# Decoder layer with self-attention, cross-attention and a routed mixture of experts

A Trainium2 kernel in raw Bass, and a series of changes to it. Each change is traced through the code, then its result is given.

The kernel runs three phases over 4096 tokens: attention with routing, a mixture-of-experts phase, and a final sum. Each engine has its own block of instructions, and semaphores with explicit counts order the hand-overs of SBUF and PSUM buffers between engines within a phase. During cross-attention the routing bits of four successive tokens are packed into one key, and the expert phase unpacks the keys into a list of up to 96 tokens per expert. For each of 64 experts GpSimd gathers rows, the tensor engine computes gate, up and down products, and the weighted rows are scattered with accumulation into two DRAM sums; a shared expert fills banks `P[0:6]` before the routed ones use them. The final phase adds the overflow product and both sums to `X` and stores `out`.

## The inputs

The reference program's inputs, by name, type and shape:

~~~text
x: float32 [64, 64, 256]
ctx_512: float32 [64, 64, 64]
L0_attn_Wq: float32 [16, 256, 16]
L0_attn_bq: float32 [16, 16]
L0_attn_Wk: float32 [4, 256, 16]
L0_attn_bk: float32 [4, 16]
L0_attn_Wv: float32 [4, 256, 16]
L0_attn_bv: float32 [4, 16]
L0_xattn_Wc: float32 [256, 256]
L0_xattn_bc: float32 [256]
L0_ffn_gate_weight: float32 [64, 256]
L0_ffn_Wg: float32 [64, 176, 256]
L0_ffn_Wu: float32 [64, 176, 256]
L0_ffn_Wd: float32 [64, 256, 176]
L0_ffn_Sg: float32 [352, 256]
L0_ffn_Su: float32 [352, 256]
L0_ffn_Sd: float32 [256, 352]
~~~

## The kernel

This version passes the check below. Parts that the changes do not touch are left out, as marked.

~~~python
import concourse.bass as bass
from concourse import mybir
from contextlib import ExitStack
F32 = mybir.dt.float32
BF16 = mybir.dt.bfloat16
I32 = mybir.dt.int32
U32 = mybir.dt.uint32
ALU = mybir.AluOpType
ACT = mybir.ActivationFunctionType
AX = mybir.AxisListType
B, S, E = 64, 64, 256
H, G, D = 16, 4, 16
NT = B * S // 128
GT = 4
NG = NT // GT
GB = 2 * GT
TOK = 128 * GT
HH = H // 2
HQ = H // 4
ZROW = (B * S + 96) * E // (128 * NG)
NZ = 262
FIRST, LAST = -12, 2 * NT + 10
VW = D + 1
SCALE = 0.25
EPS = 1e-5
MASKED = -1e30
NR = 3
NE, M = 64, 176
MH = M // 2
MS = 352
NGRP, TOPG, TOPK = 8, 3, 6
CAP = 96
EB = 8
NOKEY = float(2 ** 20)
BT = 4
NB = NT * 128 // BT // 2
GBL = TOK // BT
UNIT = 2 ** BT
ROUND = float(3 * 2 ** (22 + BT))
def due(value):
    return not isinstance(value, int) or value > 0
def ready(eng, value):
    return value if isinstance(value, int) else eng.to_reg(value)
def first(i):
    return isinstance(i, int) and i == 0
def before(i):
    return None if first(i) else i - 1
def unrolled(body, n):
    for i in range(n):
        body(i, i < n - 1)
# ... lines 51 to 57 left out
    def __init__(self, uses):
        self.uses = uses
        self.at = {name: j for j, (name, _) in enumerate(uses)}
    def bank(self, name):
        return self.at[name] % NR
    def filled(self, name):
        return self.at[name] + 1
    def saved(self, name):
        j = self.at[name]
        who = self.uses[j][1]
        return who, sum(w == who for _, w in self.uses[:j + 1])
    def emptied(self, name):
        j = self.at[name] - NR
        return self.saved(self.uses[j][0]) if j >= 0 else None
def pair_of(j):
    r, c, m = j // 4, j // 2 % 2, j % 2
    return 4 * c + 2 * r + m
def key_rows(g):
    h = (g - NG) // (NG // 2)
    return slice(NE * h, NE * (h + 1))
def weight_rows(g):
    h = 1 - (g - NG) // (NG // 2)
    return slice(NE * h, NE * (h + 1))
def half_blocks(g):
    i = (g - NG) % (NG // 2)
    return slice(GBL * i, GBL * (i + 1))
def half_cols(g):
    i = (g - NG) % (NG // 2)
    return slice(TOK * i, TOK * (i + 1))
def is_self(g):
    return 0 <= g < NG
def is_cross(g):
    return NG <= g < 2 * NG
def crossed(m):
    return NT <= m < 2 * NT
def routed(g):
    return NG <= g < 2 * NG
# ... lines 95 to 132 left out
def attention_phase(nc, ctx, mem, w):
    def sem(name):
        return ctx.enter_context(nc.semaphore(f"a_{name}"))
# ... lines 136 to 193 left out
    KDMA = 16 * H
    def bank(name):
        return banks[ring.bank(name)]
    def saved(name):
        who, count = ring.saved(name)
        return saver[who], count
    def emptied(name):
        who, count = ring.emptied(name)
        return saver[who], count
    with nc.Block() as block:
# ... lines 204 to 217 left out
            def zero_rows(q):
                for y in w["sums"]:
                    sp.dma_start(y.rearrange("r e -> (r e)").rearrange("(q p a b) -> q p a b", q=NG, p=128, b=NZ)[q],
                                 zeros[:, 0:NZ].unsqueeze(1).to_broadcast([128, ZROW // NZ, NZ])).then_inc(s_zd, 16)
            def late_inputs():
                sp.dma_start(w["wc_sb"][:], w["wc"].rearrange("(c p) n -> p c n", p=128)).then_inc(s_ctx, 16)
                sp.dma_start(w["bc_sb"][:], w["bc"].partition_broadcast(128)).then_inc(s_ctx, 16)
                sp.dma_start(gate[:], w["gate"].rearrange("(c p) n -> p c n", p=128)).then_inc(s_ctx, 16)
# ... lines 226 to 234 left out
            def store_rows(g):
                sp.wait_ge(s_xn, GT * (g - NG + 1))
                sp.dma_start(rows[g - NG, :, :, 0:E], xhT[:, g % 2].rearrange("p c (a e) -> p (c a) e", e=E)).then_inc(s_row[g % 2], 16)
            def store_weights(g):
                sp.wait_ge(s_wa, g - NG + 1)
                sp.dma_start(rows[g - NG, :, :, E:E + NE], wa[:, g % 2, :, weight_rows(g)]).then_inc(s_wst[g % 2], 16)
# ... lines 241 to 268 left out
        def _(pe):
            def empty_bank(name):
                if ring.emptied(name):
                    pe.wait_ge(*emptied(name))
                return bank(name)
# ... lines 274 to 300 left out
            def queries(g, c):
                project((f"Q{c}", g), lambda e: w["wq_sb"][:, e, 128 * c:128 * (c + 1)], g)
# ... lines 303 to 395 left out
            def weights_t(g):
                out = empty_bank(("WP", g))
                if g == NG:
                    pe.wait_ge(s_pk, 1 + BT)
                pe.wait_ge(s_te, 5 * (g - NG + 1))
                for t in range(GT):
                    last = nc.tensor.matmul(out[NE:128, 128 // BT * t:128 // BT * (t + 1)],
                                            wa[:, g % 2, t, key_rows(g)], pack[:], start=True, stop=True)
                last.then_inc(s_packed, 1)
                pe.wait_ge(s_wa, g - NG + 1)
                for t in range(GT):
                    last = nc.tensor.transpose(out[0:NE, 128 * t:128 * (t + 1)], wa[:, g % 2, t, weight_rows(g)], ident[:])
                last.then_inc(s_fill, 1)
# ... lines 409 to 506 left out
            def out_t(m):
                name = ("OT", m)
                act.wait_ge(s_fill, ring.filled(name))
                nc.scalar.copy(oT[:, m % 2].rearrange("p c q -> p (c q)"), bank(name)[:, 0:E]).then_inc(s_act, 1)
# ... lines 511 to 540 left out
            def logit_exp(g):
                act.wait_ge(*saved(("LT", g)))
                nc.scalar.activation(lg[:], lg[:], ACT.Exp).then_inc(s_ex, 1)
            def weights_t(g):
                name = ("WP", g)
                act.wait_ge(s_fill, ring.filled(name))
                nc.scalar.copy(mem["wt"][weight_rows(g), half_cols(g)], bank(name)[0:NE, :]).then_inc(s_wk, 1)
            def exp(m):
                act.wait_ge(s_sub, m + 1)
                nc.scalar.activation(E_[:, m % 2, :], E_[:, m % 2, :], ACT.Exp).then_inc(s_exp, 1)
# ... lines 551 to 754 left out
        def _(pool):
# ... lines 756 to 768 left out
            def route_deviation(g):
# ... lines 770 to 776 left out
                pool.wait_ge(s_rpw, 2 * i + 1)
                nc.gpsimd.tensor_tensor(rnmr[:, k, :], rmv[:, k, :, 0], rrstd[:, k, :], ALU.mult).then_inc(s_rpw, 1)
                pool.wait_ge(s_rpw, 2 * i + 2)
                nc.gpsimd.tensor_scalar(rnmr[:, k, :], rnmr[:, k, :], -1.0, None, ALU.mult).then_inc(s_rrs, 1)
            def keep(g):
                i = g - NG
                pool.wait_ge(s_gm, 5 * (i + 1))
                nc.gpsimd.tensor_tensor(tmp[:].rearrange("p t (g e) -> p (t g) e", e=NE // NGRP),
                                        lg[:].rearrange("p t (g e) -> p (t g) e", e=NE // NGRP),
                                        gm[:].unsqueeze(2).to_broadcast([128, GT * NGRP, NE // NGRP]),
                                        ALU.mult).then_inc(s_kept, 1)
                pool.wait_ge(s_kept, i + 1)
                nc.gpsimd.tensor_tensor(sc[:], tmp[:], r4[:].unsqueeze(2).to_broadcast([128, GT, NE]),
                                        ALU.mult).then_inc(s_scaled, 1)
            def weigh(g):
                i = g - NG
                pool.wait_ge(s_scaled, i + 1)
                pool.wait_ge(s_te, 5 * (i + 1))
                if i >= 2:
                    pool.wait_ge(s_wst[g % 2], 16 * (i // 2))
                nc.gpsimd.tensor_tensor(wa[:, g % 2, :, weight_rows(g)], sc[:], wa[:, g % 2, :, key_rows(g)],
                                        ALU.mult).then_inc(s_wa, 1)
            def residual(m):
                pool.wait_ge(s_att, m + 1)
                nc.gpsimd.tensor_tensor(X[:, m, :], X[:, m, :], att[:, m % 2, :], ALU.add).then_inc(s_res, 1)
            def bias(g):
                i = g - NG
# ... lines 804 to 809 left out
            def values(g):
# ... lines 811 to 813 left out
                for h in range(2):
                    nc.gpsimd.tensor_scalar(vbd[:, g % 2, :, :, h, 0:D],
                                            w["ctx2"][:, i % 2].rearrange("p b (g d) -> p b g d", d=D),
                                            mem["halfmask"][:, h:h + 1], None, ALU.mult).then_inc(s_vb, 1)
            nc.gpsimd.memset(kbd[1][:], 0.0).then_inc(s_clr, 1)
            pool.wait_ge(s_clr, 1)
# ... lines 820 to 824 left out
            def pack_matrix():
                nc.gpsimd.memset(pack[:], 0.0).then_inc(s_pk, 1)
                for i in range(BT):
                    pool.wait_ge(s_pk, i + 1)
                    nc.gpsimd.affine_select(out=pack[:], in_=pack[:], compare_op=ALU.not_equal,
                                            fill=float(2 ** (BT - 1 - i)), base=-i, pattern=[[-BT, 128 // BT]],
                                            channel_multiplier=1).then_inc(s_pk, 1)
            for m in range(FIRST, LAST):
                if m == 8:
# ... lines 834 to 850 left out
GE = 5
def late_pieces():
    out = []
    for g in range(GE, NG):
        out += [("U", g, u) for u in range(6)] + [("D", g, t) for t in range(GT)]
    return out
def moe_phase(nc, ctx, mem, w):
    def sem(name):
        return ctx.enter_context(nc.semaphore(f"m_{name}"))
# ... lines 860 to 862 left out
    xg, xT, sil, hid, wcol, own, lastone, lastrow = (
        mem[k] for k in ("xg", "xT", "sil", "hid", "wcol", "own", "lastone", "lastrow"))
    P = mem["banks"]
    sgu, sd, wgu, wd = w["sgu_sb"], w["sd_sb"], w["wgu_sb"], w["wd_sb"]
    s_w = w["s_w"]
    MC = [(0, 128), (128, 128), (256, MS - 256)]
    XP, GP, DP = P[0:2], P[2:4], P[4:6]
    LATE = late_pieces()
    LU = {(g, u): k for k, (kind, g, u) in enumerate(LATE) if kind == "U"}
    LD = {(g, t): k for k, (kind, g, t) in enumerate(LATE) if kind == "D"}
    AHEAD = 8
    def at_slot(e):
        k = AHEAD + e // 2
        return k if e % 2 == 0 and k < len(LATE) else None
# ... lines 877 to 910 left out
    s_esil = sem("expert_silu")
    s_h = sem("expert_hidden")
    s_d = sem("expert_down")
    s_o = sem("weighted")
    s_s = [sem(f"added{k}") for k in range(2)]
    s_l = [sem(f"last_stored{j}") for j in range(EB)]
    def late_drained(k):
        kind, g, n = LATE[k]
        i = g - GE
        if kind == "D":
            return s_ladd, GT * i + n + 1
        return (s_lsil if n % 2 == 0 else s_lhid), 3 * i + n // 2 + 1
    with nc.Block() as block:
        @block.sync
        def _(sp):
            def store_last(e):
                sp.wait_ge(s_o, e + 1)
                sp.dma_start(w["lasts"][e:e + 1, :], outs[CAP - 1:CAP, e % EB, :]).then_inc(s_l[e % EB], 16)
            sp.dma_start(sgu[:], w["sgu"].rearrange("(c p) n -> p c n", p=128)).then_inc(s_in, 16)
            sp.dma_start(sd[:, 0:2, :], w["sd"][0:256].rearrange("(c p) n -> p c n", p=128)).then_inc(s_in, 16)
            sp.dma_start(sd[0:MS - 256, 2, :], w["sd"][256:MS]).then_inc(s_in, 16)
            for j in range(EB):
                sp.dma_start(wgu[:, j, :], w["wgu"][j]).then_inc(s_w[j], 16)
                sp.dma_start(wd[:, j, :], w["wd"][j]).then_inc(s_w[j], 16)
            for e in range(NE):
                if e + EB < NE:
                    sp.wait_ge(s_gu, e + 1)
                    sp.dma_start(wgu[:, e % EB, :], w["wgu"][e + EB]).then_inc(s_w[e % EB], 16)
                    sp.wait_ge(s_d, e + 1)
                    sp.dma_start(wd[:, e % EB, :], w["wd"][e + EB]).then_inc(s_w[e % EB], 16)
                if e >= 1:
                    store_last(e - 1)
            store_last(NE - 1)
            for j in range(EB):
                sp.wait_ge(s_l[j], 16 * (NE // EB))
        @block.tensor
        def _(pe):
            def up(g, u, out):
                c, k = u // 2, u % 2
                m0, m = MC[c]
# ... lines 951 to 959 left out
            def early_up(g):
                for u in range(6):
                    if g >= 1:
                        pe.wait_ge(s_sil, 6 * (g - 1) + u + 1)
                    up(g, u, P[u]).then_inc(s_up, 1)
            def early_down(g):
                for b in range(2):
                    if g >= 1:
                        pe.wait_ge(s_sh, 2 * (g - 1) + b + 1)
                    pe.wait_ge(s_hid, 3 * (g + 1))
                    down(2 * b, P[6 + b][:, 0:E])
                    down(2 * b + 1, P[6 + b][:, E:2 * E]).then_inc(s_dn, 1)
            def late(k):
                kind, g, n = LATE[k]
                out = P[6 + k % 2]
                if k < 2:
                    pe.wait_ge(s_sh, 2 * (GE - 1) + k + 1)
                else:
                    pe.wait_ge(*late_drained(k - 2))
                if kind == "U":
                    up(g, n, out).then_inc(s_late, 1)
                else:
                    pe.wait_ge(s_lhid, 3 * (g - GE + 1))
                    down(n, out[:, 0:E]).then_inc(s_late, 1)
            def rows_t(e):
# ... lines 985 to 988 left out
                for c in range(2):
                    last = nc.tensor.transpose(XP[e % 2][0:128, CAP * c:CAP * (c + 1)],
                                               xg[:, j, 128 * c:128 * (c + 1)], ident[0:CAP, 0:CAP])
                last.then_inc(s_x, 1)
            def gate_up(e):
                j = e % EB
                pe.wait_ge(s_w[j], 32 * (e // EB + 1))
                pe.wait_ge(s_xe, e + 1)
                if e >= 2:
                    pe.wait_ge(s_h, e - 1)
                for u in range(4):
                    for c in range(2):
                        last = nc.tensor.matmul(GP[e % 2][0:MH, CAP * u:CAP * (u + 1)],
                                                wgu[:, j, 4 * MH * c + MH * u:4 * MH * c + MH * (u + 1)],
                                                xT[:, e % 2, c, :], start=c == 0, stop=c == 1)
                last.then_inc(s_gu, 1)
            def expert_down(e):
                j = e % EB
                pe.wait_ge(s_h, e + 1)
                if e >= 2:
                    pe.wait_ge(s_o, e - 1)
                for u in range(2):
                    last = nc.tensor.matmul(DP[e % 2][0:CAP, 0:E], hid[:, e % 2, u, :],
                                            wd[:, j, E * u:E * (u + 1)], start=u == 0, stop=u == 1)
                last.then_inc(s_d, 1)
            pe.wait_ge(s_in, 48)
            early_up(0)
            for g in range(1, GE):
                early_up(g)
                early_down(g - 1)
            pe.wait_ge(s_sil, 6 * (GE - 1) + 1)
            pe.wait_ge(s_tok, 7)
            nc.tensor.transpose(P[0][0:CAP, 0:NE], tokf[NE:128, :], ident[NE:128, NE:128]).then_inc(s_tt, 1)
            early_down(GE - 1)
            for k in range(AHEAD):
                late(k)
            for e in range(NE + 2):
                if at_slot(e) is not None:
# ... lines 1027 to 1034 left out
        def _(act):
            def gate(g):
                for c, (m0, m) in enumerate(MC):
                    act.wait_ge(s_up, 6 * g + 2 * c + 1)
                    if g >= 1:
                        act.wait_ge(s_hid, 3 * (g - 1) + c + 1)
                    nc.scalar.activation(sg[0:m, c, :], P[2 * c][0:m, :], ACT.Silu).then_inc(s_sil, 1)
                    act.wait_ge(s_up, 6 * g + 2 * c + 2)
                    nc.scalar.copy(su[0:m, c, :], P[2 * c + 1][0:m, :]).then_inc(s_sil, 1)
            def save_down(g):
                for b in range(2):
                    act.wait_ge(s_dn, 2 * g + b + 1)
                    if g >= 1:
                        act.wait_ge(s_add, g)
                    nc.scalar.copy(sh[:, 2 * b:2 * b + 2, :].rearrange("p t e -> p (t e)"), P[6 + b][:]).then_inc(s_sh, 1)
            def late_silu(k):
                kind, g, n = LATE[k]
                if kind == "U" and n % 2 == 0:
                    c, m = n // 2, MC[n // 2][1]
                    act.wait_ge(s_late, k + 1)
                    if g == GE:
                        act.wait_ge(s_hid, 3 * GE)
                    else:
                        act.wait_ge(s_lhid, 3 * (g - GE - 1) + c + 1)
                    nc.scalar.activation(sg[0:m, c, :], P[6 + k % 2][0:m, :], ACT.Silu).then_inc(s_lsil, 1)
            def save(e):
                act.wait_ge(s_x, e + 1)
                if e >= 2:
                    act.wait_ge(s_gu, e - 1)
                nc.scalar.copy(xT[:, e % 2].rearrange("p c s -> p (c s)"), XP[e % 2][:, 0:2 * CAP]).then_inc(s_xe, 1)
            def silu(e):
                act.wait_ge(s_gu, e + 1)
                if e >= 2:
                    act.wait_ge(s_h, e - 1)
                nc.scalar.activation(sil[:, e % 2], GP[e % 2][0:MH, 0:2 * CAP], ACT.Silu).then_inc(s_esil, 1)
            gate(0)
            for g in range(1, GE):
                gate(g)
                save_down(g - 1)
            save_down(GE - 1)
            for k in range(AHEAD):
                late_silu(k)
            for e in range(NE + 1):
                if at_slot(e) is not None:
                    late_silu(at_slot(e))
                if e < NE:
                    save(e)
                if e >= 1:
                    silu(e - 1)
        @block.gpsimd
        def _(pool):
            def hidden(g):
                for c, (m0, m) in enumerate(MC):
                    pool.wait_ge(s_sil, 6 * g + 2 * c + 2)
                    if g >= 1:
                        pool.wait_ge(s_dn, 2 * g)
                    nc.gpsimd.tensor_tensor(hT[0:m, c, :], sg[0:m, c, :], su[0:m, c, :], ALU.mult).then_inc(s_hid, 1)
            def add(g):
                pool.wait_ge(s_sh, 2 * (g + 1))
                nc.gpsimd.tensor_tensor(X[:, GT * g:GT * (g + 1), :], X[:, GT * g:GT * (g + 1), :], sh[:],
                                        ALU.add).then_inc(s_add, 1)
            def last_token():
                rows = slice(0, 128)
                pool.wait_ge(s_min, 4)
                pool.wait_ge(s_slot, 2)
                v = lastk[rows, 0:1]
                base, left = lastk[rows, 1:2], lastk[rows, 2:3]
                nc.gpsimd.tensor_scalar(base, v, -(UNIT - 1) / 2, ROUND, ALU.add, ALU.add).then_inc(s_bit, 1)
                pool.wait_ge(s_bit, 1)
                nc.gpsimd.tensor_scalar(base, base, -ROUND, None, ALU.add).then_inc(s_bit, 1)
                pool.wait_ge(s_bit, 2)
                nc.gpsimd.tensor_tensor(left, v, base, ALU.subtract).then_inc(s_bit, 1)
                nc.gpsimd.tensor_scalar(off[rows, :], off[rows, :], base, None, ALU.subtract).then_inc(s_bit, 1)
                for i in range(BT):
                    bit = float(2 ** (BT - 1 - i))
                    pool.wait_ge(s_bit, 4 + 2 * i)
                    nc.gpsimd.tensor_scalar(bits[rows, i:i + 1], left, bit, bit, ALU.is_ge, ALU.mult).then_inc(s_bit, 1)
                    pool.wait_ge(s_bit, 5 + 2 * i)
                    nc.gpsimd.tensor_tensor(left, left, bits[rows, i:i + 1], ALU.subtract).then_inc(s_bit, 1)
                pool.wait_ge(s_bit, 4 + 2 * BT)
                nc.gpsimd.tensor_scalar(bits[rows, :], bits[rows, :], 0.0, None, ALU.is_gt).then_inc(s_bit, 1)
                pool.wait_ge(s_bit, 5 + 2 * BT)
                nc.gpsimd.tensor_tensor(off[rows, :], off[rows, :], bits[rows, :], ALU.mult).then_inc(s_bit, 1)
                pool.wait_ge(s_bit, 6 + 2 * BT)
                nc.gpsimd.tensor_scalar(bits[rows, :], bits[rows, :], 0.0, -NOKEY, ALU.is_equal, ALU.mult).then_inc(s_bit, 1)
                pool.wait_ge(s_bit, 7 + 2 * BT)
                nc.gpsimd.tensor_tensor(off[rows, :], off[rows, :], bits[rows, :], ALU.add).then_inc(s_bit, 1)
            def gather(e):
                j = e % EB
                if e >= EB:
                    pool.wait_ge(s_x, e - EB + 1)
                    pool.wait_ge(s_wc, e - EB + 1)
                pool.indirect_dma_start(xg[:, j, :], None, w["rows"],
                                        bass.IndirectOffsetOnAxis(ap=tokens[:, e:e + 1], axis=0)).then_inc(s_g[j], 16)
            def scatter(e):
                pool.wait_ge(s_o, e + 1)
                if e >= 2:
                    pool.wait_ge(s_s[e % 2], 16 * (e // 2))
                pool.indirect_dma_start(w["sums"][e % 2],
                                        bass.IndirectOffsetOnAxis(ap=targets[:, e:e + 1], axis=0),
                                        outs[:, e % EB, :], None, compute_op=ALU.add).then_inc(s_s[e % 2], 16)
            nc.gpsimd.iota(slot[:], pattern=[[UNIT, CAP]], base=0, channel_multiplier=0,
                           allow_small_or_imprecise_dtypes=True).then_inc(s_slot, 1)
            nc.gpsimd.iota(off[:], pattern=[[UNIT, BT]], base=0, channel_multiplier=0,
                           allow_small_or_imprecise_dtypes=True).then_inc(s_slot, 1)
            nc.gpsimd.memset(own[:], 1.0).then_inc(s_one, 1)
            nc.gpsimd.memset(lastone[:], 0.0).then_inc(s_one, 1)
            nc.gpsimd.memset(lastrow[:], 0.0).then_inc(s_one, 1)
            pool.wait_ge(s_one, 3)
            for m, fill in ((own, 0.0), (lastone, 1.0), (lastrow, float(NT * 128 + CAP - 1))):
                nc.gpsimd.affine_select(out=m[:], in_=m[:], compare_op=ALU.not_equal, fill=fill, base=-(CAP - 1),
                                        pattern=[[0, 1]], channel_multiplier=1).then_inc(s_one, 1)
            hidden(0)
            nc.gpsimd.tensor_scalar(nz[:], key[:], 0.0, NOKEY, ALU.is_equal, ALU.mult).then_inc(s_nz, 1)
            pool.wait_ge(s_nz, 1)
            nc.gpsimd.tensor_tensor(nz[:], nz[:], key[:], ALU.add).then_inc(s_nz, 1)
            hidden(1)
            nc.gpsimd.iota(tk[:], pattern=[[-UNIT, NT * 64]], base=NT * 128 * UNIT, channel_multiplier=0,
                           allow_small_or_imprecise_dtypes=True).then_inc(s_tk, 1)
            add(0)
            hidden(2)
            add(1)
            last_token()
            for g in range(3, GE):
                hidden(g)
                add(g - 1)
            pool.wait_ge(s_list, 1)
            for e in range(EB):
                gather(e)
            add(GE - 1)
# ... lines 1165 to 1175 left out
        def _(dve):
            def late_drain(k):
                kind, g, n = LATE[k]
                out = P[6 + k % 2]
                if kind == "U" and n % 2 == 1:
                    c, m = n // 2, MC[n // 2][1]
                    dve.wait_ge(s_late, k + 1)
                    dve.wait_ge(s_lsil, 3 * (g - GE) + c + 1)
                    nc.vector.tensor_tensor(hT[0:m, c, :], sg[0:m, c, :], out[0:m, :], ALU.mult).then_inc(s_lhid, 1)
                elif kind == "D":
                    x = X[:, GT * g + n, :]
                    dve.wait_ge(s_late, k + 1)
                    nc.vector.tensor_tensor(x, out[:, 0:E], x, ALU.add).then_inc(s_ladd, 1)
            def weights(e):
                j = e % EB
                dve.wait_ge(s_g[j], 16 * (e // EB + 1))
                nc.vector.tensor_scalar(wcol[:, j:j + 1], xg[:, j, E + e:E + e + 1], own[:], lastone[:],
                                        ALU.mult, ALU.add).then_inc(s_wc, 1)
            def hidden(e):
                dve.wait_ge(s_esil, e + 1)
                if e >= 2:
                    dve.wait_ge(s_d, e - 1)
                nc.vector.tensor_tensor(hid[:, e % 2].rearrange("p u s -> p (u s)"), sil[:, e % 2],
                                        GP[e % 2][0:MH, 2 * CAP:4 * CAP], ALU.mult).then_inc(s_h, 1)
            def weigh(e):
                j = e % EB
                dve.wait_ge(s_d, e + 1)
                dve.wait_ge(s_wc, e + 1)
                if e >= EB:
                    dve.wait_ge(s_s[e % 2], 16 * ((e - EB) // 2 + 1))
                    dve.wait_ge(s_l[j], 16 * (e // EB))
                nc.vector.tensor_scalar(outs[:, j, :], DP[e % 2][0:CAP, 0:E], wcol[:, j:j + 1], None,
                                        ALU.mult).then_inc(s_o, 1)
            rounds = CAP // 8
            for r in range(rounds):
# ... lines 1211 to 1217 left out
            dve.wait_ge(s_nz, 2)
            nc.vector.tensor_reduce(lastk[:, 3:4], nz[:], AX.X, ALU.min).then_inc(s_min, 1)
            dve.wait_ge(s_top1, rounds)
            nc.vector.tensor_scalar(low[:], top1[:], -(UNIT - 1) / 2, ROUND, ALU.add, ALU.add).then_inc(s_unp, 1)
            dve.wait_ge(s_unp, 1)
            nc.vector.tensor_scalar(low[:], low[:], -ROUND, None, ALU.add).then_inc(s_unp, 1)
            dve.wait_ge(s_min, 1)
            nc.vector.tensor_copy(lastk[NE:128, 4:5], lastk[0:NE, 3:4]).then_inc(s_min, 1)
            nc.vector.tensor_copy(lastk[0:NE, 4:5], lastk[NE:128, 3:4]).then_inc(s_min, 1)
            dve.wait_ge(s_unp, 2)
            nc.vector.tensor_tensor(left[:], top1[:], low[:], ALU.subtract).then_inc(s_unp, 1)
            dve.wait_ge(s_min, 3)
            nc.vector.tensor_tensor(lastk[:, 0:1], lastk[:, 3:4], lastk[:, 4:5], ALU.min).then_inc(s_min, 1)
            for i in range(BT):
                bit = float(2 ** (BT - 1 - i))
                dve.wait_ge(s_unp, 3 * i + 3)
                nc.vector.tensor_scalar(cand[:, i, :], left[:], bit, None, ALU.is_ge).then_inc(s_unp, 1)
                dve.wait_ge(s_unp, 3 * i + 4)
                nc.vector.scalar_tensor_tensor(out=left[:], in0=cand[:, i, :], scalar=-bit, in1=left[:],
                                               op0=ALU.mult, op1=ALU.add).then_inc(s_unp, 1)
                nc.vector.scalar_tensor_tensor(out=cand[:, i, :], in0=low[:], scalar=float(UNIT * i), in1=cand[:, i, :],
                                               op0=ALU.subtract, op1=ALU.mult).then_inc(s_unp, 1)
            dve.wait_ge(s_unp, 3 * BT + 3)
            every = cand[:].rearrange("p i s -> p (i s)")
            for r in range(rounds):
# ... lines 1243 to 1260 left out
            nc.vector.tensor_scalar(thr[0:NE, :], top[NE:128, CAP - 2:CAP - 1], float(UNIT * NT * 64), None,
                                    ALU.add).then_inc(s_thr, 1)
            dve.wait_ge(s_bit, 8 + 2 * BT)
            nc.vector.tensor_reduce(lastk[NE:128, 2:3], off[NE:128, :], AX.X, ALU.max).then_inc(s_tok, 1)
            nc.vector.tensor_scalar(mark[NE:128, :], top[NE:128, :], 0.0, None, ALU.is_equal).then_inc(s_tok, 1)
            dve.wait_ge(s_tok, 1)
            nc.vector.tensor_scalar(lastk[NE:128, 5:6], lastk[NE:128, 2:3], float(-UNIT * NT * 128),
                                    NOKEY + UNIT * (CAP - 1), ALU.is_lt, ALU.mult).then_inc(s_tok, 1)
            dve.wait_ge(s_tok, 2)
            dve.wait_ge(s_slot, 1)
            nc.vector.tensor_tensor(mark[NE:128, :], mark[NE:128, :], slot[NE:128, :], ALU.mult).then_inc(s_tok, 1)
            dve.wait_ge(s_tok, 3)
            nc.vector.tensor_tensor(lastk[NE:128, 2:3], lastk[NE:128, 2:3], lastk[NE:128, 5:6],
                                    ALU.add).then_inc(s_tok, 1)
            dve.wait_ge(s_tok, 4)
            nc.vector.scalar_tensor_tensor(out=mark[NE:128, :], in0=top[NE:128, :], scalar=-1.0,
                                           in1=mark[NE:128, :], op0=ALU.mult, op1=ALU.add).then_inc(s_tok, 1)
            dve.wait_ge(s_tok, 6)
            nc.vector.tensor_scalar(tokf[NE:128, 0:CAP - 1], mark[NE:128, 0:CAP - 1], 1.0 / UNIT, float(NT * 128),
                                    ALU.mult, ALU.add)
            nc.vector.tensor_scalar(tokf[NE:128, CAP - 1:CAP], lastk[NE:128, 2:3], 1.0 / UNIT, float(NT * 128),
                                    ALU.mult, ALU.add).then_inc(s_tok, 1)
            dve.wait_ge(s_tt, 1)
            nc.vector.tensor_copy(tokens[:], P[0][0:CAP, 0:NE]).then_inc(s_list, 1)
            dve.wait_ge(s_one, 6)
            nc.vector.tensor_scalar(targets[:], P[0][0:CAP, 0:NE], own[:], lastrow[:], ALU.mult,
                                    ALU.add).then_inc(s_list, 1)
            dve.wait_ge(s_thr, 2)
            dve.wait_ge(s_tk, 1)
            nc.vector.scalar_tensor_tensor(out=wt[:], in0=tk[:], scalar=thr[:], in1=wt[:], op0=ALU.is_lt,
                                           op1=ALU.mult).then_inc(s_over, 1)
# ... lines 1292 to 1302 left out
def final_phase(nc, ctx, mem, w):
    def sem(name):
        return ctx.enter_context(nc.semaphore(f"f_{name}"))
    X, wt, lastsb, y0, y1 = (mem[k] for k in ("X", "wt", "lastsb", "y0", "y1"))
    P = mem["banks"]
# ... lines 1308 to 1318 left out
        def _(sp):
            for h in range(2):
                sp.dma_start(lastsb[NE * h:NE * (h + 1), :], w["lasts"]).then_inc(s_last, 16)
            for g in range(NG):
                sp.dma_start(y0[:, GT * g:GT * (g + 1), :], sums[0][g]).then_inc(s_y[g], 16)
                sp.dma_start(y1[:, GT * g:GT * (g + 1), :], sums[1][g]).then_inc(s_y[g], 16)
        @block.scalar
        def _(act):
            for g in range(NG):
                act.wait_ge(s_x, g + 1)
                act.dma_start(out[g], X[:, GT * g:GT * (g + 1), :]).then_inc(s_out, 16)
            act.wait_ge(s_out, 16 * NG)
        @block.tensor
        def _(pe):
            pe.wait_ge(s_last, 32)
            for b in range(2 * NG):
                if b >= 8:
                    pe.wait_ge(s_xo, b - 7)
                for t in range(2):
                    at = 256 * (b % NG) + 128 * t
                    rows = weight_rows(NG + b // 2)
                    last = nc.tensor.matmul(P[b % 8][:, E * t:E * (t + 1)], wt[rows, at:at + 128], lastsb[rows, :],
                                            start=True, stop=True)
                last.then_inc(s_ov, 1)
        @block.gpsimd
        def _(pool):
            for g in range(NG):
                rows = slice(GT * g, GT * (g + 1))
                pool.wait_ge(s_y[g], 32)
                nc.gpsimd.tensor_tensor(y0[:, rows, :], y0[:, rows, :], y1[:, rows, :], ALU.add).then_inc(s_sum, 1)
        @block.vector
        def _(dve):
            def over(b):
                dve.wait_ge(s_ov, b + 1)
                xt = X[:, 2 * b:2 * b + 2, :]
                nc.vector.tensor_tensor(xt, P[b % 8][:].rearrange("p (t e) -> p t e", e=E), xt, ALU.add).then_inc(s_xo, 1)
            for b in range(4):
                over(b)
            for g in range(NG):
                if 2 * g + 4 < 2 * NG:
                    over(2 * g + 4)
                    over(2 * g + 5)
                dve.wait_ge(s_sum, g + 1)
                dve.wait_ge(s_xo, 2 * g + 2)
                rows = slice(GT * g, GT * (g + 1))
                nc.vector.tensor_tensor(X[:, rows, :], X[:, rows, :], y0[:, rows, :], ALU.add).then_inc(s_x, 1)
def decoder_layer(nc, x, ctx_rows, wq, bq, wk, bk, wv, bv, wc, bc, gate, sgu, sd, wgu, wd, out):
    ctx = ExitStack()
    with ctx:
        def sb(name, shape, dt=F32):
            return stack[-1].enter_context(nc.sbuf_tensor(name, shape, dt))
        def pb(name, shape, dt=F32):
            return stack[-1].enter_context(nc.psum_tensor(name, shape, dt))
        stack = [ctx]
        rows_d = nc.dram_tensor("rows_d", (NT * 128 + CAP, E + NE), F32, kind="Internal").ap()
        sums_d = [nc.dram_tensor(f"sum{k}_d", (NT * 128 + CAP, E), F32, kind="Internal").ap() for k in range(2)]
        lasts_d = nc.dram_tensor("lasts_d", (NE, E), F32, kind="Internal").ap()
# ... lines 1376 to 1431 left out
        s_const = ctx.enter_context(nc.semaphore("constants"))
        s_zero = ctx.enter_context(nc.semaphore("const_fill"))
        s_vconst = ctx.enter_context(nc.semaphore("constants_dve"))
        w["s_in"] = ctx.enter_context(nc.semaphore("inputs"))
        w["s_x0"] = ctx.enter_context(nc.semaphore("x_first"))
        w["s_x"] = ctx.enter_context(nc.semaphore("x_rest"))
        w["s_ctx"] = ctx.enter_context(nc.semaphore("ctx"))
        w["n_in"], w["n_x"] = 16 * 6, 16 * (NG - 1)
        with nc.Block() as block:
            @block.gpsimd
            def _(pool):
                for n, (m, value) in enumerate(((mem["ident"], 0.0), (mem["mask"], 0.0))):
                    nc.gpsimd.memset(m[:], value).then_inc(s_zero, 1)
                pool.wait_ge(s_zero, 2)
                nc.gpsimd.affine_select(out=mem["ident"][:], in_=mem["ident"][:], compare_op=ALU.not_equal, fill=1.0,
                                        base=0, pattern=[[-1, 128]], channel_multiplier=1).then_inc(s_const, 1)
                for h in range(2):
                    m = mem["mask"][64 * h:64 * (h + 1), :].rearrange("p (h k) -> p h k", k=S)
                    pool.wait_ge(s_const, h + 1)
                    nc.gpsimd.affine_select(out=m, in_=m, compare_op=ALU.is_ge, fill=MASKED,
                                            base=0, pattern=[[0, HQ], [-1, S]],
                                            channel_multiplier=1).then_inc(s_const, 1)
                pool.wait_ge(s_const, 3)
                nc.gpsimd.memset(mem["half_pow"][:], -0.5).then_inc(s_const, 1)
                for h in range(2):
                    pool.wait_ge(s_const, 4 + h)
                    nc.gpsimd.iota(mem["desc"][NE * h:NE * (h + 1), :], pattern=[[-BT * UNIT, NB]],
                                   base=(NT * 128 - BT * NB * h) * UNIT, channel_multiplier=0,
                                   allow_small_or_imprecise_dtypes=True).then_inc(s_const, 1)
            @block.vector
            def _(dve):
                for h in range(2):
                    nc.vector.memset(mem["halfmask"][64 * h:64 * (h + 1), h:h + 1], 1.0)
                    nc.vector.memset(mem["halfmask"][64 * h:64 * (h + 1), 1 - h:2 - h], 0.0)
                nc.vector.memset(mem["kbd"][0][:], 0.0)
                nc.vector.memset(zeros[:], 0.0)
                dve.wait_ge(s_const, 1)
                nc.vector.tensor_copy(mem["ident_bf"][:], mem["ident"][:]).then_inc(s_vconst, 1)
            @block.sync
            def _(sp):
                x_rows = x.rearrange("(n p) e -> p n e", p=128)
                sp.dma_start(mem["X"][:, 0:GT, :], x_rows[:, 0:GT, :]).then_inc(w["s_x0"], 16)
                sp.dma_start(w["wkv_sb"][:, :, 0:G * D], wk.rearrange("(c p) n -> p c n", p=128)).then_inc(w["s_in"], 16)
                sp.dma_start(w["wkv_sb"][:, :, G * D:], wv.rearrange("(c p) n -> p c n", p=128)).then_inc(w["s_in"], 16)
                sp.dma_start(w["bkv_sb"][0:64, :], bk).then_inc(w["s_in"], 16)
                sp.dma_start(w["bkv_sb"][64:128, :], bv).then_inc(w["s_in"], 16)
                sp.dma_start(w["bq_sb"][:], bq).then_inc(w["s_in"], 16)
                sp.dma_start(w["wq_sb"][:], wq.rearrange("(c p) n -> p c n", p=128)).then_inc(w["s_in"], 16)
        attention_phase(nc, ctx, mem, w)
        attn.close()
        stack.pop()
        mem["banks"] = [pb(f"bank{k}", [128, 512]) for k in range(8)]
        mem["tokens"] = sb("tokens", [CAP, NE], I32)
        mem["targets"] = sb("targets", [CAP, NE], I32)
        w["sgu_sb"] = sb("sgu_sb", [128, 2, 2 * MS])
        w["sd_sb"] = sb("sd_sb", [128, 3, E])
        w["wgu_sb"] = sb("wgu_sb", [128, EB, 8 * MH])
        w["wd_sb"] = sb("wd_sb", [MH, EB, 2 * E])
        w["s_w"] = [ctx.enter_context(nc.semaphore(f"expert_weights{j}")) for j in range(EB)]
        moe = ExitStack()
        stack.append(moe)
        for name, shape in (("kw", [128, NB]), ("nz", [128, NB]), ("tk", [128, NT * 64]), ("outs", [CAP, EB, E]), ("top1", [128, CAP]),
                            ("low", [128, CAP]), ("left", [128, CAP]), ("cand", [128, BT, CAP]), ("off", [128, BT]), ("bits", [128, BT]),
                            ("top2", [128, CAP]), ("both", [128, 2 * CAP]),
                            ("thr", [128, 1]), ("top", [128, CAP]), ("tokf", [128, CAP]), ("slot", [128, CAP]),
                            ("mark", [128, CAP]), ("lastk", [128, 6]), ("sg", [128, 3, TOK]), ("su", [128, 3, TOK]),
                            ("hT", [128, 3, TOK]), ("sh", [128, GT, E]), ("xg", [CAP, EB, E + NE]),
                            ("xT", [128, 2, 2, CAP]), ("sil", [MH, 2, 2 * CAP]), ("hid", [MH, 2, 2, CAP]),
                            ("wcol", [CAP, EB]), ("own", [CAP, 1]), ("lastone", [CAP, 1]), ("lastrow", [CAP, 1])):
            mem[name] = sb(name, shape)
        moe_phase(nc, ctx, mem, w)
        for _ in range(2):
            stack.pop().close()
        mem["lastsb"] = sb("lastsb", [128, E])
        mem["y0"] = sb("y0", [128, NT, E])
        mem["y1"] = sb("y1", [128, NT, E])
        final_phase(nc, ctx, mem, w)
def kernel(**inputs):
    import numpy as np
    import concourse.bacc as bacc
    from concourse.bass_utils import run_bass_kernel_spmd
    a = {k.replace("L0_", ""): np.asarray(v) for k, v in inputs.items()}
    def rows_first(x):
        return x.transpose(1, 0, 2).reshape(E, -1)
    up = np.concatenate([a["ffn_Wg"], a["ffn_Wu"]], axis=1)
    arrays = {
        "x": a["x"].reshape(B * S, E),
        "ctx_rows": a["ctx_512"].reshape(B * S, G * D),
        "wq": rows_first(a["attn_Wq"]),
        "bq": a["attn_bq"].reshape(2, 128).T,
        "wk": rows_first(a["attn_Wk"]),
        "bk": a["attn_bk"].reshape(G * D, 1),
        "wv": rows_first(a["attn_Wv"]),
        "bv": a["attn_bv"].reshape(G * D, 1),
        "wc": a["xattn_Wc"].T,
        "bc": a["xattn_bc"],
        "gate": a["ffn_gate_weight"].T,
        "sgu": np.concatenate([a["ffn_Sg"], a["ffn_Su"]], axis=0).T,
        "sd": a["ffn_Sd"].T,
        "wgu": up.transpose(0, 2, 1).reshape(NE, 2, 128, 2 * M).transpose(0, 2, 1, 3).reshape(NE, 128, 4 * M),
        "wd": a["ffn_Wd"].transpose(0, 2, 1).reshape(NE, 2, MH, E).transpose(0, 2, 1, 3).reshape(NE, MH, 2 * E),
    }
    nc = bacc.Bacc("TRN2", target_bir_lowering=False, num_devices=1)
    ins, aps = {}, {}
    for name, x in arrays.items():
        ins[f"in_{name}_dram"] = np.ascontiguousarray(x)
        aps[name] = nc.dram_tensor(f"in_{name}_dram", x.shape, mybir.dt.from_np(x.dtype), kind="ExternalInput").ap()
    aps["out"] = nc.dram_tensor("out_dram", (B * S, E), F32, kind="ExternalOutput").ap()
    decoder_layer(nc, **aps)
    r = run_bass_kernel_spmd(nc, [ins], core_ids=[0])
    return r.results[0]["out_dram"].reshape(B, S, E)
~~~

## The check

Each version is built for the chip and then run in the instruction-level simulator with its race detector on. The run must end, and the outputs must be finite and agree with the reference within bounds. A version can fail by a data race (a PSUM bank conflict among them), a semaphore race, a deadlock, NaN or inf, wrong values, a read of memory that it has not written, or a refusal by the build. The simulator fills memory that was never written with NaN and refuses most reads of bytes that still belong to an earlier tile.

## Change 1, to the kernel above

~~~diff
--- before.py
+++ after.py
@@ -26,7 +26,8 @@
 MASKED = -1e30
 NR = 3
 NE, M = 64, 176
-MH = M // 2
+MA = 112
+MB = M - MA
 MS = 352
 NGRP, TOPG, TOPK = 8, 3, 6
 CAP = 96
@@ -923,6 +924,9 @@
     with nc.Block() as block:
         @block.sync
         def _(sp):
+            def down_weights(e):
+                for u, (m0, m) in enumerate(((0, MA), (MA, MB))):
+                    sp.dma_start(wd[0:m, e % EB, E * u:E * (u + 1)], w["wd"][e, m0:m0 + m]).then_inc(s_w[e % EB], 16)
             def store_last(e):
                 sp.wait_ge(s_o, e + 1)
                 sp.dma_start(w["lasts"][e:e + 1, :], outs[CAP - 1:CAP, e % EB, :]).then_inc(s_l[e % EB], 16)
@@ -931,13 +935,13 @@
             sp.dma_start(sd[0:MS - 256, 2, :], w["sd"][256:MS]).then_inc(s_in, 16)
             for j in range(EB):
                 sp.dma_start(wgu[:, j, :], w["wgu"][j]).then_inc(s_w[j], 16)
-                sp.dma_start(wd[:, j, :], w["wd"][j]).then_inc(s_w[j], 16)
+                down_weights(j)
             for e in range(NE):
                 if e + EB < NE:
                     sp.wait_ge(s_gu, e + 1)
                     sp.dma_start(wgu[:, e % EB, :], w["wgu"][e + EB]).then_inc(s_w[e % EB], 16)
                     sp.wait_ge(s_d, e + 1)
-                    sp.dma_start(wd[:, e % EB, :], w["wd"][e + EB]).then_inc(s_w[e % EB], 16)
+                    down_weights(e + EB)
                 if e >= 1:
                     store_last(e - 1)
             store_last(NE - 1)
@@ -992,14 +996,14 @@
                 last.then_inc(s_x, 1)
             def gate_up(e):
                 j = e % EB
-                pe.wait_ge(s_w[j], 32 * (e // EB + 1))
+                pe.wait_ge(s_w[j], 48 * (e // EB + 1))
                 pe.wait_ge(s_xe, e + 1)
                 if e >= 2:
                     pe.wait_ge(s_h, e - 1)
-                for u in range(4):
+                for u, (m0, m) in enumerate(((0, MA), (2 * MA, 2 * MB), (MA, MA))):
                     for c in range(2):
-                        last = nc.tensor.matmul(GP[e % 2][0:MH, CAP * u:CAP * (u + 1)],
-                                                wgu[:, j, 4 * MH * c + MH * u:4 * MH * c + MH * (u + 1)],
+                        last = nc.tensor.matmul(GP[e % 2][0:m, CAP * u:CAP * (u + 1)],
+                                                wgu[:, j, 2 * M * c + m0:2 * M * c + m0 + m],
                                                 xT[:, e % 2, c, :], start=c == 0, stop=c == 1)
                 last.then_inc(s_gu, 1)
             def expert_down(e):
@@ -1007,9 +1011,9 @@
                 pe.wait_ge(s_h, e + 1)
                 if e >= 2:
                     pe.wait_ge(s_o, e - 1)
-                for u in range(2):
-                    last = nc.tensor.matmul(DP[e % 2][0:CAP, 0:E], hid[:, e % 2, u, :],
-                                            wd[:, j, E * u:E * (u + 1)], start=u == 0, stop=u == 1)
+                for u, m in enumerate((MA, MB)):
+                    last = nc.tensor.matmul(DP[e % 2][0:CAP, 0:E], hid[0:m, e % 2, u, :],
+                                            wd[0:m, j, E * u:E * (u + 1)], start=u == 0, stop=u == 1)
                 last.then_inc(s_d, 1)
             pe.wait_ge(s_in, 48)
             early_up(0)
@@ -1066,7 +1070,7 @@
                 act.wait_ge(s_gu, e + 1)
                 if e >= 2:
                     act.wait_ge(s_h, e - 1)
-                nc.scalar.activation(sil[:, e % 2], GP[e % 2][0:MH, 0:2 * CAP], ACT.Silu).then_inc(s_esil, 1)
+                nc.scalar.activation(sil[:, e % 2], GP[e % 2][:, 0:2 * CAP], ACT.Silu).then_inc(s_esil, 1)
             gate(0)
             for g in range(1, GE):
                 gate(g)
@@ -1195,8 +1199,10 @@
                 dve.wait_ge(s_esil, e + 1)
                 if e >= 2:
                     dve.wait_ge(s_d, e - 1)
-                nc.vector.tensor_tensor(hid[:, e % 2].rearrange("p u s -> p (u s)"), sil[:, e % 2],
-                                        GP[e % 2][0:MH, 2 * CAP:4 * CAP], ALU.mult).then_inc(s_h, 1)
+                nc.vector.tensor_tensor(hid[0:MA, e % 2, 0, :], sil[0:MA, e % 2, 0:CAP],
+                                        GP[e % 2][0:MA, 2 * CAP:3 * CAP], ALU.mult)
+                nc.vector.tensor_tensor(hid[0:MB, e % 2, 1, :], sil[0:MB, e % 2, CAP:2 * CAP],
+                                        GP[e % 2][MB:2 * MB, CAP:2 * CAP], ALU.mult).then_inc(s_h, 1)
             def weigh(e):
                 j = e % EB
                 dve.wait_ge(s_d, e + 1)
@@ -1485,8 +1491,8 @@
         mem["targets"] = sb("targets", [CAP, NE], I32)
         w["sgu_sb"] = sb("sgu_sb", [128, 2, 2 * MS])
         w["sd_sb"] = sb("sd_sb", [128, 3, E])
-        w["wgu_sb"] = sb("wgu_sb", [128, EB, 8 * MH])
-        w["wd_sb"] = sb("wd_sb", [MH, EB, 2 * E])
+        w["wgu_sb"] = sb("wgu_sb", [128, EB, 4 * M])
+        w["wd_sb"] = sb("wd_sb", [MA, EB, 2 * E])
         w["s_w"] = [ctx.enter_context(nc.semaphore(f"expert_weights{j}")) for j in range(EB)]
         moe = ExitStack()
         stack.append(moe)
@@ -1496,7 +1502,7 @@
                             ("thr", [128, 1]), ("top", [128, CAP]), ("tokf", [128, CAP]), ("slot", [128, CAP]),
                             ("mark", [128, CAP]), ("lastk", [128, 6]), ("sg", [128, 3, TOK]), ("su", [128, 3, TOK]),
                             ("hT", [128, 3, TOK]), ("sh", [128, GT, E]), ("xg", [CAP, EB, E + NE]),
-                            ("xT", [128, 2, 2, CAP]), ("sil", [MH, 2, 2 * CAP]), ("hid", [MH, 2, 2, CAP]),
+                            ("xT", [128, 2, 2, CAP]), ("sil", [128, 2, 2 * CAP]), ("hid", [MA, 2, 2, CAP]),
                             ("wcol", [CAP, EB]), ("own", [CAP, 1]), ("lastone", [CAP, 1]), ("lastrow", [CAP, 1])):
             mem[name] = sb(name, shape)
         moe_phase(nc, ctx, mem, w)
@@ -1513,7 +1519,7 @@
     a = {k.replace("L0_", ""): np.asarray(v) for k, v in inputs.items()}
     def rows_first(x):
         return x.transpose(1, 0, 2).reshape(E, -1)
-    up = np.concatenate([a["ffn_Wg"], a["ffn_Wu"]], axis=1)
+    up = np.concatenate([a["ffn_Wg"][:, :MA], a["ffn_Wu"][:, :MA], a["ffn_Wg"][:, MA:], a["ffn_Wu"][:, MA:]], axis=1)
     arrays = {
         "x": a["x"].reshape(B * S, E),
         "ctx_rows": a["ctx_512"].reshape(B * S, G * D),
@@ -1529,7 +1535,7 @@
         "sgu": np.concatenate([a["ffn_Sg"], a["ffn_Su"]], axis=0).T,
         "sd": a["ffn_Sd"].T,
         "wgu": up.transpose(0, 2, 1).reshape(NE, 2, 128, 2 * M).transpose(0, 2, 1, 3).reshape(NE, 128, 4 * M),
-        "wd": a["ffn_Wd"].transpose(0, 2, 1).reshape(NE, 2, MH, E).transpose(0, 2, 1, 3).reshape(NE, MH, 2 * E),
+        "wd": a["ffn_Wd"].transpose(0, 2, 1),
     }
     nc = bacc.Bacc("TRN2", target_bir_lowering=False, num_devices=1)
     ins, aps = {}, {}
~~~

The change splits each expert's 176 hidden rows as 112 and 64 instead of 88 and 88, with three gate/up matmul groups and separate `wd` loads. Two things are to be checked: whether rows 112 to 127 of `GP[e % 2]`, read by `silu`, hold written data, and whether `GP[e % 2][MB:2 * MB, CAP:2 * CAP]` holds the up values matching `sil[0:MB, e % 2, CAP:2 * CAP]`.

`GP` is `P[2:4]`, the banks of `u` = 2 and 3 in `early_up`. The shared expert's `gate` reads `P[2 * c][0:m, :]` and `P[2 * c + 1][0:m, :]` with `c` = 1 and `m` = 128, so all 128 rows of both banks are written before expert 0. Group 0 of `gate_up` then writes rows 0 to 111 of columns 0 to 95. The Trainium skill's PSUM page says a matmul leaves data on inactive partitions untouched. Rows 112 to 127 of those columns hold old finite data, and of those columns `hidden` takes only `sil[0:MA, e % 2, 0:CAP]`.

The host array `up` holds 112 gate, 112 up, 64 gate and 64 up rows. Group 1 starts at 224, so partitions 0 to 63 receive gate rows 112 to 175 and partitions 64 to 127 their up rows: the halves match.

Only the second multiply increments `s_h`. Its PSUM input starts in quadrant 2 after one in quadrant 0, and the skill's VectorE page holds such an instruction until earlier ones finish. `s_w[j]` gains 16 + 32 = 48 per expert, the count awaited.

Verdict: it passes the check.

Result: the version passed the check.

## Change 2, on top of change 1

~~~diff
--- before.py
+++ after.py
@@ -400,7 +400,7 @@
                     pe.wait_ge(s_pk, 1 + BT)
                 pe.wait_ge(s_te, 5 * (g - NG + 1))
                 for t in range(GT):
-                    last = nc.tensor.matmul(out[NE:128, 128 // BT * t:128 // BT * (t + 1)],
+                    last = nc.tensor.matmul(out[key_rows(g), 128 // BT * t:128 // BT * (t + 1)],
                                             wa[:, g % 2, t, key_rows(g)], pack[:], start=True, stop=True)
                 last.then_inc(s_packed, 1)
                 pe.wait_ge(s_wa, g - NG + 1)
~~~

The change makes the packing matmul in `weights_t` write its output to rows `key_rows(g)` of the `WP` bank instead of the fixed rows `NE:128`. Two things are to be checked: whether the packed values stay intact until read when the transposes write `out[0:NE]`, and whether the reader that waits on `s_packed` takes them from the rows `key_rows(g)`.

`NG` is 8, so `g` runs from 8 to 15, and `key_rows(g)` is rows 0 to 63 for 8 to 11 and rows 64 to 127 for 12 to 15. For the first four groups the packing matmuls now write rows 0 to 63, columns 0 to 127. Before the transposes stands only `pe.wait_ge(s_wa, g - NG + 1)`, raised by `weigh`, which waits on `s_scaled`, `s_te` and `s_wst`, none of them a read of the packed values. The transpose for `t` = 0 writes `out[0:NE, 0:128]`, the same bytes, so the packed values are replaced by weights.

In the passing version it starts from, every group's packed values lay in rows `NE:128`, and the diff touches no reader. The reader therefore still takes rows 64 to 127. For groups 8 to 11 neither the matmuls nor the transposes write those rows, which keep what an earlier use of the ring bank left.

Four groups of 512 tokens, 2048 of 4096, get selection bits unrelated to their routing. The experts gather and scatter wrong rows, and the output is wrong.

Verdict: it gives wrong values.

Result: the version gave wrong values.

~~~text
output 0 (64, 64, 256): relative error 1.066e+00 (under 2e-2 is asked for); farthest at (43, 49, 132): -19.138343811035156 for 32.70724105834961
~~~

## Change 3, to the kernel above

~~~diff
--- before.py
+++ after.py
@@ -1017,7 +1017,7 @@
                 early_up(g)
                 early_down(g - 1)
             pe.wait_ge(s_sil, 6 * (GE - 1) + 1)
-            pe.wait_ge(s_tok, 7)
+            pe.wait_ge(s_tok, 6)
             nc.tensor.transpose(P[0][0:CAP, 0:NE], tokf[NE:128, :], ident[NE:128, NE:128]).then_inc(s_tt, 1)
             early_down(GE - 1)
             for k in range(AHEAD):
@@ -1093,32 +1093,6 @@
                 pool.wait_ge(s_sh, 2 * (g + 1))
                 nc.gpsimd.tensor_tensor(X[:, GT * g:GT * (g + 1), :], X[:, GT * g:GT * (g + 1), :], sh[:],
                                         ALU.add).then_inc(s_add, 1)
-            def last_token():
-                rows = slice(0, 128)
-                pool.wait_ge(s_min, 4)
-                pool.wait_ge(s_slot, 2)
-                v = lastk[rows, 0:1]
-                base, left = lastk[rows, 1:2], lastk[rows, 2:3]
-                nc.gpsimd.tensor_scalar(base, v, -(UNIT - 1) / 2, ROUND, ALU.add, ALU.add).then_inc(s_bit, 1)
-                pool.wait_ge(s_bit, 1)
-                nc.gpsimd.tensor_scalar(base, base, -ROUND, None, ALU.add).then_inc(s_bit, 1)
-                pool.wait_ge(s_bit, 2)
-                nc.gpsimd.tensor_tensor(left, v, base, ALU.subtract).then_inc(s_bit, 1)
-                nc.gpsimd.tensor_scalar(off[rows, :], off[rows, :], base, None, ALU.subtract).then_inc(s_bit, 1)
-                for i in range(BT):
-                    bit = float(2 ** (BT - 1 - i))
-                    pool.wait_ge(s_bit, 4 + 2 * i)
-                    nc.gpsimd.tensor_scalar(bits[rows, i:i + 1], left, bit, bit, ALU.is_ge, ALU.mult).then_inc(s_bit, 1)
-                    pool.wait_ge(s_bit, 5 + 2 * i)
-                    nc.gpsimd.tensor_tensor(left, left, bits[rows, i:i + 1], ALU.subtract).then_inc(s_bit, 1)
-                pool.wait_ge(s_bit, 4 + 2 * BT)
-                nc.gpsimd.tensor_scalar(bits[rows, :], bits[rows, :], 0.0, None, ALU.is_gt).then_inc(s_bit, 1)
-                pool.wait_ge(s_bit, 5 + 2 * BT)
-                nc.gpsimd.tensor_tensor(off[rows, :], off[rows, :], bits[rows, :], ALU.mult).then_inc(s_bit, 1)
-                pool.wait_ge(s_bit, 6 + 2 * BT)
-                nc.gpsimd.tensor_scalar(bits[rows, :], bits[rows, :], 0.0, -NOKEY, ALU.is_equal, ALU.mult).then_inc(s_bit, 1)
-                pool.wait_ge(s_bit, 7 + 2 * BT)
-                nc.gpsimd.tensor_tensor(off[rows, :], off[rows, :], bits[rows, :], ALU.add).then_inc(s_bit, 1)
             def gather(e):
                 j = e % EB
                 if e >= EB:
@@ -1133,29 +1107,11 @@
                 pool.indirect_dma_start(w["sums"][e % 2],
                                         bass.IndirectOffsetOnAxis(ap=targets[:, e:e + 1], axis=0),
                                         outs[:, e % EB, :], None, compute_op=ALU.add).then_inc(s_s[e % 2], 16)
-            nc.gpsimd.iota(slot[:], pattern=[[UNIT, CAP]], base=0, channel_multiplier=0,
-                           allow_small_or_imprecise_dtypes=True).then_inc(s_slot, 1)
-            nc.gpsimd.iota(off[:], pattern=[[UNIT, BT]], base=0, channel_multiplier=0,
-                           allow_small_or_imprecise_dtypes=True).then_inc(s_slot, 1)
-            nc.gpsimd.memset(own[:], 1.0).then_inc(s_one, 1)
-            nc.gpsimd.memset(lastone[:], 0.0).then_inc(s_one, 1)
-            nc.gpsimd.memset(lastrow[:], 0.0).then_inc(s_one, 1)
-            pool.wait_ge(s_one, 3)
-            for m, fill in ((own, 0.0), (lastone, 1.0), (lastrow, float(NT * 128 + CAP - 1))):
-                nc.gpsimd.affine_select(out=m[:], in_=m[:], compare_op=ALU.not_equal, fill=fill, base=-(CAP - 1),
-                                        pattern=[[0, 1]], channel_multiplier=1).then_inc(s_one, 1)
             hidden(0)
             nc.gpsimd.tensor_scalar(nz[:], key[:], 0.0, NOKEY, ALU.is_equal, ALU.mult).then_inc(s_nz, 1)
             pool.wait_ge(s_nz, 1)
             nc.gpsimd.tensor_tensor(nz[:], nz[:], key[:], ALU.add).then_inc(s_nz, 1)
-            hidden(1)
-            nc.gpsimd.iota(tk[:], pattern=[[-UNIT, NT * 64]], base=NT * 128 * UNIT, channel_multiplier=0,
-                           allow_small_or_imprecise_dtypes=True).then_inc(s_tk, 1)
-            add(0)
-            hidden(2)
-            add(1)
-            last_token()
-            for g in range(3, GE):
+            for g in range(1, GE):
                 hidden(g)
                 add(g - 1)
             pool.wait_ge(s_list, 1)
~~~

The change removes `last_token` and the GpSimd fills of `slot`, `off`, `own`, `lastone`, `lastrow` and `tk`, and lowers the tensor engine's wait on `s_tok` from 7 to 6. Two things are to be checked: whether every count the vector engine awaits on `s_bit`, `s_slot`, `s_one` and `s_tk` is still reached, and whether `s_tok` at 6 guarantees that `tokf` is fully written before its transpose.

`last_token` raises `s_bit` by 4, then by 2 x `BT` = 8, then by 4, sixteen in all, and its own waits count that series from 1 to 15. `dve.wait_ge(s_bit, 8 + 2 * BT)` asks for exactly 16. Those increments are gone, so the vector engine stops before the `tensor_reduce` into `lastk[NE:128, 2:3]`. Its waits on `s_slot`, `s_one` and `s_tk` have lost their increments too, but stand later on the queue.

That reduce carries the first increment of `s_tok`, which stays 0. The tensor engine has finished `early_down` 0 to 3, so `s_dn` is 8, and it parks at `pe.wait_ge(s_tok, 6)`, ahead of the transpose and `early_down(GE - 1)`. ScalarE's `save_down(4)` needs `s_dn` at 9, GpSimd needs `s_list`, which follows the transpose, and SP needs `s_gu` from a later `gate_up(0)`. Nothing can advance.

The count 6 is a second fault: the sixth increment is the last write of `mark`, before `tokf` is written. It is never met, because the count never leaves 0.

Verdict: it deadlocks.

Result: the version deadlocked.

~~~text
DeadlockException: Deadlock detected!
simulate(): machine quiescent with 10 timeline(s) still parked — deadlock:
  Core 0: DVE is stuck at I-10330 (TensorReduce, kernel.py:1220): m_last_bits (Sem183) is 0 and must be >= 16. Nothing found on this core adds to it.
  Core 0: ACT is stuck at I-9054 (EventSemaphore, just before kernel.py:1049): m_down (Sem171) is 8 and must be >= 9. PE I-7624 (Matmult, kernel.py:957) would add 1, but comes 7 instructions after I-7616, where PE is stuck; 1 more instruction would add to it.
  Core 0: PE is stuck at I-7616 (Matmult, kernel.py:1021): m_token_step (Sem186) is 0 and must be >= 6. DVE I-10330 (TensorReduce, kernel.py:1220) would add 1, but DVE is stuck at it; 6 more instructions would add to it.
[cut]
~~~
